# A change to a kernel

A Trainium2 kernel in raw Bass. Each change is traced through the code before it is run; then its result is given, and at the end why.

## The inputs

From the reference program:

~~~python
kernel_name = 'mk_seq_postln_d1_jaxref_r8_ee95e3'
~~~

The reference program's inputs, by name, type and shape:

~~~text
L0_attn_x: float32 [32, 256, 128]
L0_attn_ln_l_g: float32 [128]
L0_attn_ln_l_b: float32 [128]
L0_attn_ln_g_g: float32 [128]
L0_attn_ln_g_b: float32 [128]
L0_attn_wl_in: float32 [384, 128]
L0_attn_bl_in: float32 [384]
L0_attn_wl_out: float32 [128, 128]
L0_attn_bl_out: float32 [128]
L0_attn_wg_in: float32 [384, 128]
L0_attn_bg_in: float32 [384]
L0_attn_wg_out: float32 [128, 128]
L0_attn_bg_out: float32 [128]
L0_ffn_Wg: float32 [128, 8]
L0_ffn_W1: float32 [8, 128, 512]
L0_ffn_b1: float32 [8, 512]
L0_ffn_W2: float32 [8, 512, 128]
L0_ffn_b2: float32 [8, 128]
~~~

## The kernel

This version passes the check below. Parts that the changes do not touch are left out, as marked.

~~~python
from contextlib import ExitStack
import concourse.bass as bass
from concourse import mybir
F32 = mybir.dt.float32
BF16 = mybir.dt.bfloat16
U32 = mybir.dt.uint32
ALU = mybir.AluOpType
ACT = mybir.ActivationFunctionType
AX = mybir.AxisListType.X
P = 128
B, S, D = 32, 256, 128
T = B * S
# ... lines 13 to 16 left out
PAIR = 2 * S
LPAIR = B * LW // PAIR
NPAIR = LPAIR + T // PAIR
LU = 2 * LPAIR
U = LU + B
AHEAD = 2
LEAD = 10
TERMS = 6
STACK = TERMS * DH
HALF = 64
MASKROW = STACK
NBLK = S // LW
MAXROW = MASKROW + NBLK
KMAX = MAXROW
KEXP = MAXROW + 3
E, F = 8, 512
FT = F // P
CAP = T // E
# ... lines 35 to 40 stand in the diff
def wait(eng, sem, value):
    if value > 0:
        eng.wait_ge(sem, value)
hold = wait
class Chain:
    def __init__(self, sem, steps):
        self.sem, self.steps, self.base, self.k = sem, steps, 0, 0
    def start(self, n):
        self.base, self.k = n * self.steps, 0
    def link(self, eng, ins):
        ins.then_inc(self.sem, 1)
        self.k += 1
        eng.wait_ge(self.sem, self.base + self.k)
    def end(self):
        assert self.k == self.steps, (self.k, self.steps)
def rows(ap, start, count):
    return ap[bass.ds(start, count)]
def is_local(u):
    return u < LU
def there(u):
    return 0 <= u < U
def routes(u):
    return LU <= u < U
def batch(u):
    return u - LU
def build(nc, x, wqkv, bqk, bv_row, ln_cols, wo, bo_row, wg, w1, b1, w2, b2,
          eye_in, tri_in, blockq_in, blockk_in, tokid_in, slot_in, prio_in, out):
    ctx = ExitStack()
    with ctx:
        def sb(name, shape, dt=F32):
            return ctx.enter_context(nc.sbuf_tensor(name, shape, dt))
        c = dict(
            ident=sb("ident", [P, P]), ident_bf=sb("ident_bf", [P, P], BF16), tri=sb("tri", [P, P]),
# ... lines 74 to 76 left out
            tokid=sb("tokid", [P, 2]), slot0=sb("slot0", [P, 2, E]), prio=sb("prio", [P, 2, E]), base=sb("base", [P, 2, E]),
            empty=sb("empty", [P, ROW]))
        q_stack = nc.dram_tensor("q_stack", [NPAIR, P, TERMS, PAIR], BF16, kind="Internal").ap()
        k_stack = nc.dram_tensor("k_stack", [NPAIR, P, TERMS, PAIR], BF16, kind="Internal").ap()
        x_local = nc.dram_tensor("x_local", [B, LW, D], F32, kind="Internal").ap()
        routed = nc.dram_tensor("routed", [T, ROW], F32, kind="Internal").ap()
        needed_first = dict(ident=eye_in, wqkv=wqkv, ln=ln_cols, bqk=bqk)
        needed_later = dict(bv=bv_row, wo=wo, bo=bo_row, tri=tri_in, wg=wg, tokid=tokid_in, slot0=slot_in, prio=prio_in)
        layer(nc, ctx, c, x, needed_first, needed_later, blockq_in, blockk_in, q_stack, k_stack, x_local, routed, out,
              (w1, b1, w2, b2))
def layer(nc, ctx, c, x, needed_first, needed_later, blockq_in, blockk_in, q_stack, k_stack, x_local, routed, out,
          expert_weights):
    def sb(name, shape, dt=F32):
        return ctx.enter_context(nc.sbuf_tensor(name, shape, dt))
    def ps(name, shape):
        return ctx.enter_context(nc.psum_tensor(name, shape, F32))
    def sem(name):
        return ctx.enter_context(nc.semaphore(name))
# ... lines 95 to 116 left out
    prob = sb("prob", [P, 8, 2 * 2 * S])
    mx = sb("mx", [P, 2, 2, NH])
    mrest = sb("mrest", [P, 2, 2, 8])
    mpart = sb("mpart", [P, 2, 2, 2, 3, 4], BF16)
    mT = sb("mT", [24, 2, S], BF16)
    oT = sb("oT", [P, 2 * S])
    rden = sb("rden", [P, 4, 8])
    oN = sb("oN", [P, 2, D])
    turned_T = sb("turned_T", [P, 2 * S])
    xr = sb("xr", [P, 2, 2, D])
    y = sb("y", [P, 2, 2, D])
    stats = sb("stats", [P, 2, 6])
# ... lines 129 to 137 stand in the diff
    gsum = sb("gsum", [P, 2])
    pri = sb("pri", [P, 2, E])
    pmax = sb("pmax", [P, 2])
    mask = sb("mask", [P, 2, E], BF16)
    count = sb("count", [P, 3, E])
    loc = sb("loc", [P, 2, 2, E])
    beyond = sb("beyond", [P, 2, E])
    place = sb("place", [P, 2, E])
    locslot = sb("locslot", [P, 2, E])
    slot = sb("slot", [P, 3, 2], U32)
    ps_b = ps("ps_b", [P, 2, 2 * S])
    ps_a = ps("ps_a", [P, 3, 2 * S])
    ps_o = ps("ps_o", [P, 2 * S])
    ps_m = ps("ps_m", [P, 2 * S])
    ps_f = ps("ps_f", [P, PAIR])
    ps_m_bf = ps_m[:].bitcast(BF16)
    first_loaded = sem("first_loaded")
    later_loaded = sem("later_loaded")
# ... lines 156 to 202 left out
    oN_turned = sem("oN_turned")
    turned_copied = sem("turned_copied")
    projected = sem("projected")
    xr_ready = sem("xr_ready")
    y_ready = sem("y_ready")
    y_stored = [sem("y_stored0"), sem("y_stored1")]
    split_chain = Chain(sem("split_chain"), 3)
    rden_ready = sem("rden_ready")
    stats_taken = sem("stats_taken")
    stats_ready = sem("stats_ready")
    dev_chain = Chain(sem("dev_chain"), 2)
# ... lines 214 to 219 stand in the diff
    x1_turned = sem("x1_turned")
    logits_ready = sem("logits_ready")
    logits_read = sem("logits_read")
    gexp_ready = sem("gexp_ready")
    mask_ready = sem("mask_ready")
    gate_ready = sem("gate_ready")
    counted = sem("counted")
    counts_copied = sem("counts_copied")
    lmax_ready = sem("lmax_ready")
    pri_ready = sem("pri_ready")
    pmax_ready = sem("pmax_ready")
    gsum_ready = sem("gsum_ready")
    place_chain = Chain(sem("place_chain"), 4)
    places_ready = sem("places_ready")
# ... lines 234 to 240 stand in the diff
    def x_count(p):
        return sum(64 if kind(n) else 16 for n in range(p % 3, p + 1, 3))
    def first_pair(s):
        return s // 2 + AHEAD if s % 2 == 0 and s // 2 + AHEAD < NPAIR else None
    def second_pair(s):
        return s // 2 + AHEAD if s % 2 == 1 and s // 2 + AHEAD < NPAIR else None
    def banks(p):
        if p < AHEAD:
            return dict(x=ps_f[:], q=ps_b[:, 0], k=ps_b[:, 1], v=ps_a[:, 2])
        return dict(x=ps_f[:], q=ps_f[:], k=ps_f[:], v=ps_f[:])
    @block.sync
    def _(sp):
        def load_x(p):
# ... lines 254 to 259 left out
            else:
                sp.dma_start(xt[:, b], rows(x_t, 4 * (p - LPAIR), 4).rearrange("t p d -> p t d")).then_inc(x_loaded[b], 16)
        def store_stacks(p):
            sp.wait_ge(part2_ready, p + 1)
            for s, stack in enumerate((q_stack, k_stack)):
                for k, (t0, n) in enumerate(((0, 3), (3, 2), (5, 1))):
                    if s == 0:
                        src = part[:, p % 2, 0, k:k + 1, :].to_broadcast([P, n, PAIR])
# ... lines 268 to 270 left out
        def place_mask():
            sp.wait_ge(stacks_cleared, 2)
            sp.wait_ge(mask_cast, 2)
            for e in range(2):
                for dst, src in ((qs, block_qb), (ks, block_kb)):
                    at = HALF * e + MASKROW
                    sp.dma_start(dst[at:at + NBLK].rearrange("p b g n -> p (b g) n"),
                                 src[:].unsqueeze(1).to_broadcast([NBLK, 3 * NH // 2, S])).then_inc(mask_placed, 16)
        def load_stack(u):
# ... lines 280 to 284 left out
            if LU <= u < LU + 3:
                for e in range(2):
                    at = HALF * e + MASKROW
                    sp.dma_start(qs[at:at + NBLK, b],
                                 nomask[:].to_broadcast([NBLK, NH // 2, S])).then_inc(stack_loaded[b], 16)
# ... lines 290 to 293 left out
        def load_xr(u):
# ... lines 295 to 300 left out
            if u == LU:
                sp.wait_ge(y_stored[0], 32)
            if u == LU + 3:
                sp.wait_ge(y_stored[0], 64)
                sp.wait_ge(y_stored[1], 64)
            at = batch(u)
            sp.dma_start(xr[0:LW, h, 0], x_local[at]).then_inc(xr_loaded[h], 16)
            sp.dma_start(xr[LW:P, h, 0], x[at, LW:P, :]).then_inc(xr_loaded[h], 16)
            sp.dma_start(xr[:, h, 1], x[at, P:S, :]).then_inc(xr_loaded[h], 16)
        def place_max(u, half):
            sp.wait_ge(mT_ready, 2 * u + half + 1)
            for e in range(2):
                at = HALF * e + MAXROW
                sp.dma_start(qs[at:at + 3, u % 3, 4 * half:4 * half + 4, :],
                             mT[12 * e:12 * e + 12, half, :]).then_inc(max_rows[half], 16)
        def store_y(u):
            sp.wait_ge(y_ready, u + 1)
            for t in range(2):
                sp.dma_start(x_local[8 * u + 4 * t:8 * u + 4 * t + 4],
                             y[:, u % 2, t]).then_inc(y_stored[u % 2], 16)
        def clear_routed(u):
            sp.wait_ge(constants_set, 1)
            for k in range(2):
# ... lines 324 to 333 stand in the diff
                load_stack(u + 2)
            if there(u):
# ... lines 336 to 343 stand in the diff
                store_y(u - 2)
            if there(u + 1):
                place_max(u + 1, 0)
            if p is not None and p + 2 < NPAIR:
                load_x(p + 2)
            if u % 2 == 1 and (u + 1) // 2 + 1 < NPAIR:
                store_stacks((u + 1) // 2 + 1)
            if LU - 1 <= u < LU + 3:
                clear_routed(u)
            if u == LU + 3:
# ... lines 354 to 367 left out
    def _(pe):
        def turn_x(p, half):
# ... lines 370 to 374 left out
            for t in (2 * half, 2 * half + 1):
                last = nc.tensor.transpose(banks(p)["x"][:, t * P:(t + 1) * P], xh[:, p % 2, t], c["ident"][:])
# ... lines 377 to 405 left out
        def fold_bv():
            pe.wait_ge(bv_ordered, 1)
            for k in range(2):
                last = nc.tensor.transpose(ps_m[:, k * D:(k + 1) * D], bv_turned[:, k], c["ident"][:])
            last.then_inc(bv_is_turned, 1)
            pe.wait_ge(bv_col_ready, 1)
            pe.wait_ge(later_loaded, 16 * len(needed_later))
            for k in range(2):
                last = nc.tensor.matmul(ps_m[:, k * D:(k + 1) * D], bv_col[:, k * D:(k + 1) * D], c["wo"][:, k],
                                        start=True, stop=True)
            last.then_inc(bv_projected, 1)
        def max_pass(u, hp, e, qt):
            b = u % 3
            if hp == 0 and e == 0 and qt == 0:
                extra = 0 if u < LU else 32
# ... lines 421 to 424 left out
            if qt == 0:
# ... lines 426 to 428 left out
            keys = slice(qt * P, (qt + 1) * P) if is_local(u) else slice(0, S)
            half = slice(HALF * e, HALF * e + KMAX)
            ins = nc.tensor.matmul(ps_a[:, n % 3, qt * S:qt * S + keys.stop - keys.start],
                                   qs[half, b, hp, qt * P:(qt + 1) * P],
                                   ks[half, b, hp, keys], start=True, stop=True)
            if qt == 1:
                ins.then_inc(max_scores, 1)
        def exp_pass(u, hp, e, kt):
# ... lines 437 to 443 left out
            queries = slice(kt * P, (kt + 1) * P) if is_local(u) else slice(0, S)
            half = slice(HALF * e, HALF * e + KEXP)
            ins = nc.tensor.matmul(ps_b[:, 1 - e, kt * n:(kt + 1) * n],
# ... lines 447 to 457 left out
        def p_v(u, q, kt):
# ... lines 459 to 465 left out
            for j in range(4):
                hp, e = 2 * q + j // 2, j % 2
                at = (1 - e) * 2 * n + kt * n
                last = nc.tensor.matmul(ps_o[32 * j:32 * j + 32, col:col + n],
                                        vp[:, u % 6, kt, 4 * q + j, :],
                                        prob[:, hp, at:at + n],
# ... lines 472 to 474 left out
        def turn_max(u, half):
            pe.wait_ge(max_split, 2 * u + half + 1)
            for qt in range(2):
                last = nc.tensor.transpose(ps_m_bf[0:24, qt * P:(qt + 1) * P],
                                           mpart[:, half, qt].rearrange("p e a g -> p (e a g)"), c["ident_bf"][:])
            last.then_inc(max_turned, 1)
        def turn_o(u):
            pe.wait_ge(oT_ready, u + 1)
            for qt in range(2):
                for g in range(2):
                    last = nc.tensor.transpose(ps_m[:, (2 * qt + g) * P:(2 * qt + g + 1) * P],
                                               oT[:, g * S + qt * P:g * S + (qt + 1) * P], c["ident"][:])
            last.then_inc(o_turned, 1)
        def turn_oN(u):
            pe.wait_ge(o_normed, u + 1)
            for qt in range(2):
                last = nc.tensor.transpose(ps_m[:, qt * P:(qt + 1) * P], oN[:, qt], c["ident"][:])
            last.then_inc(oN_turned, 1)
        def project(u):
            pe.wait_ge(turned_copied, u + 1)
            for qt in range(2):
                last = nc.tensor.matmul(ps_m[:, qt * D:(qt + 1) * D], turned_T[:, qt * P:(qt + 1) * P],
                                        c["wo"][:, 1 if is_local(u) else 0], start=True, stop=True)
            last.then_inc(projected, 1)
# ... lines 499 to 505 stand in the diff
            for qt in range(2):
                last = nc.tensor.matmul(ps_m[:, S + qt * E:S + (qt + 1) * E], turned_T[:, S + qt * P:S + (qt + 1) * P],
                                        c["wg"][:], start=True, stop=True)
            last.then_inc(logits_ready, 1)
        def count_tokens(u):
            pe.wait_ge(mask_ready, batch(u) + 1)
            nc.tensor.matmul(ps_m[:, 0:2 * E], c["tri_bf"][:], mask[:].rearrange("p t e -> p (t e)"), start=True, stop=False)
            nc.tensor.matmul(ps_m[:, E:2 * E], c["ones_bf"][:], mask[:, 0], start=False, stop=True)
            nc.tensor.matmul(ps_m[:, 2 * E:3 * E], c["ones_bf"][:], mask[:, 0], start=True, stop=False)
            nc.tensor.matmul(ps_m[:, 2 * E:3 * E], c["ones_bf"][:], mask[:, 1], start=False, stop=True).then_inc(counted, 1)
        def fill(u, hp):
            first, second = first_pair(u), second_pair(u)
            if hp == 0:
                if there(u - 1):
                    p_v(u - 1, 3, 0)
                if there(u):
                    pe.wait_ge(mT_ready, 2 * u + 1)
                    wait(pe, y_ready, u - 1)
                    if routes(u - 3):
                        pe.wait_ge(logits_read, batch(u - 3) + 1)
                    turn_max(u, 1)
            if hp == 1:
                if there(u - 1):
                    p_v(u - 1, 3, 1)
                if routes(u - 3):
# ... lines 531 to 538 left out
            if hp == 2:
# ... lines 540 to 542 left out
                if there(u - 1):
                    if routes(u - 3):
                        pe.wait_ge(counts_copied, batch(u - 3) + 1)
# ... lines 546 to 559 left out
            if hp == 4:
# ... lines 561 to 564 left out
                elif not there(u - 1) and routes(u - 3):
                    pe.wait_ge(counts_copied, batch(u - 3) + 1)
                if there(u - 1):
                    turn_oN(u - 1)
                if routes(u - 2):
# ... lines 570 to 572 left out
            if hp == 5:
                if there(u):
                    p_v(u, 1, 0)
                if routes(u - 2):
# ... lines 577 to 615 left out
    def _(act):
        def scale_shift(p):
# ... lines 618 to 620 left out
            nc.scalar.activation(xg[:], banks(p)["x"], ACT.Identity, scale=c["ln"][:, k:k + 1],
                                 bias=c["ln"][:, k + 1:k + 2]).then_inc(xg_ready, 1)
        def first_part_q(p):
            act.wait_ge(projected_q, p + 1)
            wait(act, stack_stored[p % 2], 96 * (p // 2))
            nc.scalar.activation(part[:, p % 2, 0, 0], banks(p)["q"], ACT.Identity,
                                 bias=bq_scaled[:, kind(p):kind(p) + 1]).then_inc(part0_q, 1)
        def first_part_k(p):
            act.wait_ge(projected_k, p + 1)
            nc.scalar.activation(part[:, p % 2, 1, 0], banks(p)["k"], ACT.Identity,
                                 bias=c["bqk"][:, kind(p), 1:2]).then_inc(part0_k, 1)
# ... lines 632 to 646 left out
        def copy_bv():
            act.wait_ge(later_loaded, 16 * len(needed_later))
            act.wait_ge(bv_is_turned, 1)
            nc.scalar.copy(bv_col[:], ps_m[:, 0:2 * D]).then_inc(bv_col_ready, 1)
        def exponential(u, hp):
            wait(act, pv_done, 4 * u + hp // 2 - 3)
            n = 2 * (P if is_local(u) else S)
            for half in range(2):
                act.wait_ge(scores, 16 * u + 2 * hp + half + 1)
                nc.scalar.activation(prob[:, hp, half * n:(half + 1) * n], ps_b[:, half, 0:n], ACT.Exp).then_inc(exp_done, 1)
# ... lines 657 to 659 left out
            nc.scalar.copy(mT[:, half, :], ps_m_bf[0:24, 0:S]).then_inc(mT_ready, 1)
        def copy_o(u):
            act.wait_ge(pv_done, 4 * u + 4)
            wait(act, o_turned, u)
            nc.scalar.copy(oT[:], ps_o[:]).then_inc(oT_ready, 1)
        def copy_turned(u):
            first, end = (0 if there(u - 1) else S), (2 * S if routes(u - 2) else S)
            if there(u - 1):
                act.wait_ge(oN_turned, u)
                wait(act, projected, u - 1)
            if routes(u - 2):
# ... lines 671 to 689 stand in the diff
            wait(act, gate_ready, g)
            nc.scalar.activation(gexp[:], shifted[:], ACT.Exp).then_inc(gexp_ready, 1)
        def copy_counts(u):
            g = batch(u)
            act.wait_ge(counted, g + 1)
            wait(act, place_chain.sem, place_chain.steps * g)
            nc.scalar.copy(count[:].rearrange("p a e -> p (a e)"), ps_m[:, 0:3 * E]).then_inc(counts_copied, 1)
        def step(u):
            first, second = first_pair(u), second_pair(u)
            if there(u):
                exponential(u, 0)
# ... lines 701 to 705 left out
            if routes(u - 3):
                copy_counts(u - 3)
            if there(u - 1):
                copy_o(u - 1)
            if there(u):
                exponential(u, 2)
            if first is not None:
                scale_shift(first)
            if second is not None:
                second_part(second)
            if there(u):
                exponential(u, 3)
            if there(u + 1):
# ... lines 719 to 726 stand in the diff
                copy_turned(u)
            if first is not None:
                first_part_q(first)
            if second is not None:
# ... lines 731 to 738 stand in the diff
            if routes(u - 2):
                gate_exp(u - 2)
        act.dma_start(block_q[:], blockq_in).then_inc(mask_loaded, 16)
        act.dma_start(block_k[:], blockk_in).then_inc(mask_loaded, 16)
        for name, src in needed_first.items():
            act.dma_start(c[name][:], src).then_inc(first_loaded, 16)
        for name, src in needed_later.items():
            act.dma_start(c[name][:], src).then_inc(later_loaded, 16)
        act.wait_ge(pow_set, 1)
        nc.scalar.activation(warm[:], c["powm"][:], ACT.Exp)
        act.wait_ge(first_loaded, 16 * len(needed_first))
        act.wait_ge(scaled, 1)
        for p in range(AHEAD):
            scale_shift(p)
            first_part_q(p)
            first_part_k(p)
            second_part(p)
# ... lines 756 to 763 stand in the diff
        tail.scalar(act)
    @block.vector
    def _(dve):
        def input_stats(p, tiles):
            if tiles[0] == 0:
                dve.wait_ge(x_loaded[p % 3], x_count(p))
            for t in tiles:
                last = nc.vector.bn_stats(fstats[:, t], xt[:, p % 3, t])
            if tiles[-1] == 3:
                last.then_inc(fstats_taken, 1)
        def input_variance(p):
# ... lines 775 to 781 left out
            nc.vector.tensor_scalar(fveps[:], fmv[:, p % 2, :, 1], EPS, None, ALU.add).then_inc(fvar_ready, 1)
        def take_rest_q(p):
            dve.wait_ge(part0_q, p + 1)
            wait(dve, part2_ready, p)
            nc.vector.scalar_tensor_tensor(out=rest[:, 0], in0=banks(p)["q"], scalar=bq_scaled[:, kind(p):kind(p) + 1],
                                           in1=part[:, p % 2, 0, 0], op0=ALU.add, op1=ALU.subtract).then_inc(rest_q, 1)
        def take_rest_k(p):
            dve.wait_ge(part0_k, p + 1)
            wait(dve, part2_ready, p)
            nc.vector.scalar_tensor_tensor(out=rest[:, 1], in0=banks(p)["k"], scalar=c["bqk"][:, kind(p), 1:2],
                                           in1=part[:, p % 2, 1, 0], op0=ALU.add, op1=ALU.subtract).then_inc(rest_k, 1)
        def normalize_first(p):
            dve.wait_ge(frstd_ready, p + 1)
            for t in range(4):
                last = nc.vector.tensor_scalar(xh[:, p % 2, t], xt[:, p % 3, t], fmv[:, p % 2, t, 0:1],
                                               frstd[:, t:t + 1], ALU.subtract, ALU.mult)
# ... lines 798 to 803 left out
        def take_max(u, hp, e):
# ... lines 805 to 810 left out
            nc.vector.reduce_max(mx[:, u % 2, :, col],
                                 ps_a[:, n % 3].rearrange("p (t k) -> p t k", t=2)[:, :, 0:k], axis=AX).then_inc(max_done, 1)
        def add_residual(u):
            h = u % 2
            dve.wait_ge(projected, u + 1)
            if 2 <= u < LU + 2:
                dve.wait_ge(y_stored[h], 32 * (u // 2))
            dve.wait_ge(xr_ready, u + 1)
            nc.vector.tensor_tensor(y[:, h], ps_m[:, 0:2 * D].rearrange("p (t d) -> p t d", t=2), xr[:, h],
                                    ALU.add).then_inc(y_ready, 1)
# ... lines 821 to 825 left out
        def mean_variance(u):
            g = batch(u)
            dve.wait_ge(stats_taken, g + 1)
            wait(dve, x1_ready, g)
            for t in range(2):
                last = nc.vector.bn_aggr(mv[:, t], stats[:, t])
            last.then_inc(stats_ready, 1)
        turned = ps_m[:].rearrange("p (a g w) -> p a g w", a=4, w=16)
        def invert_denominators(u):
            dve.wait_ge(o_turned, u + 1)
            nc.vector.reciprocal(rden[:], turned[:, :, :, DH]).then_inc(rden_ready, 1)
        def norm_o(u):
            dve.wait_ge(rden_ready, u + 1)
            wait(dve, oN_turned, u)
            nc.vector.tensor_tensor(oN[:].rearrange("p t (g d) -> p (t g) d", d=DH).rearrange("p (a g) d -> p a g d", a=4),
                                    turned[:, :, :, 0:DH],
                                    rden[:].unsqueeze(3).to_broadcast([P, 4, 8, DH]), ALU.mult).then_inc(o_normed, 1)
        lg = ps_m[:, S:S + 2 * E].rearrange("p (t e) -> p t e", t=2)
        def logit_max(u):
            dve.wait_ge(logits_ready, batch(u) + 1)
            nc.vector.reduce_max(lmax[:], lg, axis=AX).then_inc(lmax_ready, 1)
        def shift_logits(u):
            g = batch(u)
            dve.wait_ge(lmax_ready, g + 1)
            nc.vector.tensor_tensor(shifted[:], lg, lmax[:].unsqueeze(2).to_broadcast([P, 2, E]),
                                    ALU.subtract).then_inc(logits_read, 1)
        def priorities(u):
            dve.wait_ge(logits_read, batch(u) + 1)
            nc.vector.scalar_tensor_tensor(out=pri[:], in0=shifted[:], scalar=0.0, in1=c["prio"][:],
                                           op0=ALU.is_ge, op1=ALU.mult).then_inc(pri_ready, 1)
        def top_priority(u):
            dve.wait_ge(pri_ready, batch(u) + 1)
            nc.vector.reduce_max(pmax[:], pri[:], axis=AX).then_inc(pmax_ready, 1)
        def expert_mask(u):
            g = batch(u)
            dve.wait_ge(pmax_ready, g + 1)
            wait(dve, places_ready, g)
            nc.vector.tensor_tensor(mask[:], pri[:], pmax[:].unsqueeze(2).to_broadcast([P, 2, E]),
                                    ALU.is_equal).then_inc(mask_ready, 1)
        def gate_sum(u):
            dve.wait_ge(gexp_ready, batch(u) + 1)
            nc.vector.reduce_sum(gsum[:], gexp[:], axis=AX).then_inc(gsum_ready, 1)
# ... lines 868 to 874 stand in the diff
            wait(dve, scattered[g % 3], 32 * (g // 3))
            nc.vector.reduce_max(slot[:, g % 3], locslot[:], axis=AX).then_inc(slot_ready, 1)
        def fill(u, hp, e):
            first, second = first_pair(u), second_pair(u)
            early = second + 2 if second is not None and second + 2 < NPAIR else None
            late = first + 1 if first is not None and AHEAD + 1 < first + 1 < NPAIR else None
            at = (hp, e)
            if at == (0, 0) and routes(u - 3):
                top_priority(u - 3)
            if at == (0, 1) and routes(u - 3):
                expert_mask(u - 3)
            if at == (1, 0) and routes(u - 3):
                gate_sum(u - 3)
            if at == (1, 1) and routes(u - 3):
                gate(u - 3)
            if at == (2, 0):
# ... lines 891 to 894 left out
            if at == (3, 0):
# ... lines 896 to 898 left out
            if at == (4, 0) and late is not None:
                input_variance(late)
            if at == (5, 0) and early is not None:
                input_stats(early, (0, 1))
            if at == (5, 1) and routes(u - 3):
                pick_slot(u - 3)
            if at == (6, 0) and first is not None:
                take_rest_q(first)
            if at == (6, 1):
                if there(u - 1):
                    add_residual(u - 1)
                if routes(u - 2):
                    logit_max(u - 2)
            if at == (7, 0):
                if routes(u - 2):
                    shift_logits(u - 2)
                if routes(u - 1):
                    statistics(u - 1)
            if at == (7, 1):
                if routes(u - 2):
                    priorities(u - 2)
                if routes(u - 1):
# ... lines 921 to 928 left out
        nc.vector.tensor_scalar(bq_scaled[:], c["bqk"][:, :, 0], SCALE, None, ALU.mult)
        nc.vector.tensor_scalar(c["wqkv"][:, :, 0:D], c["wqkv"][:, :, 0:D], SCALE, None, ALU.mult).then_inc(scaled, 1)
# ... lines 931 to 935 left out
        nc.vector.tensor_copy(c["ident_bf"][:], c["ident"][:])
# ... lines 937 to 947 left out
        nc.vector.memset(c["empty"][:, D + 1:ROW], NOWHERE).then_inc(constants_set, 1)
        dve.wait_ge(later_loaded, 16 * len(needed_later))
# ... lines 950 to 964 left out
        nc.vector.tensor_tensor(c["bo"][:], ps_m[:, 0:2 * D].rearrange("p (k d) -> p k d", k=2), c["bo"][:],
                                ALU.add).then_inc(bo_ready, 1)
# ... lines 967 to 978 left out
    def _(pool):
# ... lines 980 to 983 left out
        def normalize_input(p):
            pool.wait_ge(frstd_ready, p + 1)
            wait(pool, xT_ready, p - 1)
            for t in range(4):
                last = nc.gpsimd.tensor_scalar(xh[:, p % 2, t], xt[:, p % 3, t], fmv[:, p % 2, t, 0:1],
                                               frstd[:, t:t + 1], ALU.subtract, ALU.mult)
# ... lines 990 to 995 left out
        def split_max(u, half):
# ... lines 997 to 1001 left out
            split_chain.link(pool, nc.gpsimd.tensor_copy(part[:, :, :, 0], src))
            split_chain.link(pool, nc.gpsimd.tensor_tensor(r, src, part[:, :, :, 0], ALU.subtract))
            split_chain.link(pool, nc.gpsimd.tensor_copy(part[:, :, :, 1], r))
            split_chain.end()
            nc.gpsimd.tensor_tensor(part[:, :, :, 2], r, part[:, :, :, 1], ALU.subtract).then_inc(max_split, 1)
        def bias_residual(u):
            h = u % 2
            if is_local(u):
                pool.wait_ge(xr_loaded[h], 32 * (u // 2 + 1))
            else:
                pool.wait_ge(xr_loaded[h], 32 * LU // 2 + 48 * (batch(u) // 2 + 1))
            if u == 0:
                pool.wait_ge(bo_ready, 1)
            nc.gpsimd.tensor_tensor(xr[:, h], xr[:, h], c["bo"][:, 1 if is_local(u) else 0].unsqueeze(1).to_broadcast([P, 2, D]),
                                    ALU.add).then_inc(xr_ready, 1)
# ... lines 1017 to 1037 stand in the diff
            g = batch(u)
            pool.wait_ge(counts_copied, g + 1)
            if g == 0:
                pool.wait_ge(bv_ordered, 1)
            b = c["base"]
            place_chain.start(g)
            place_chain.link(pool, nc.gpsimd.tensor_tensor(loc[:], count[:, 0:2].unsqueeze(1).to_broadcast([P, 2, 2, E]),
                                                           b[:].unsqueeze(2).to_broadcast([P, 2, 2, E]), ALU.add))
            place_chain.link(pool, nc.gpsimd.tensor_scalar(beyond[:], loc[:, 0], CAP + 0.5, NOWHERE, ALU.is_gt, ALU.mult))
            place_chain.link(pool, nc.gpsimd.tensor_tensor(place[:], loc[:, 1], beyond[:], ALU.add))
            nc.gpsimd.tensor_tensor(locslot[:], place[:], mask[:], ALU.mult).then_inc(places_ready, 1)
            place_chain.link(pool, nc.gpsimd.tensor_tensor(b[:], b[:], count[:, 2:3].to_broadcast([P, 2, E]), ALU.add))
            place_chain.end()
        def scatter(u):
            g = batch(u)
            if g == 0:
# ... lines 1054 to 1066 stand in the diff
            if there(u + 1):
                split_max(u + 1, 0)
            if there(u - 1):
                bias_residual(u - 1)
            if routes(u - 3):
                queue_places(u - 3)
            if first is not None and first + 1 < NPAIR:
                input_deviation(first + 1)
                normalize_input(first + 1)
            if second is not None:
                third_part(second)
            if there(u + 1):
                split_max(u + 1, 1)
            if routes(u - 3):
# ... lines 1081 to 1097 left out
def experts(nc, ctx, c, weights, routed, out, routed_scattered, default_stored, lent):
# ... lines 1099 to 1101 left out
    def sb(name, shape, dt=F32):
        return ctx.enter_context(nc.sbuf_tensor(name, shape, dt))
    def sem(name):
        return ctx.enter_context(nc.semaphore(name))
    w1_sb = sb("w1_sb", [P, 2, F])
    w2_sb = sb("w2_sb", [P, 2, FT, D])
    b1_sb = sb("b1_sb", [P, 2, FT])
    b2_sb = sb("b2_sb", [P, 2, D])
    rows_sb = sb("rows_sb", [P, 4, CT, ROW])
    xT = sb("xT", [P, 2, CH])
    xb = sb("xb", [P, 2, CT, D])
    z = sb("z", [P, 2, CT, D])
    stats = sb("e_stats", [P, CT, 6])
    mv = sb("e_mv", [P, 2, CT, 2])
    quarter = sb("e_quarter", [P, 2, CT])
    root = sb("e_root", [P, 2, CT])
    inverse = sb("e_inverse", [P, 2, CT])
    other = sb("e_other", [P, 2, CT])
    sd = sb("e_sd", [P, 2, CT])
    rstd = sb("e_rstd", [P, 2, CT])
    set_root = sb("set_root", [P, 8])
# ... lines 1123 to 1128 stand in the diff
    rows_turned = sem("rows_turned")
    xT_ready = sem("e_xT_ready")
    hidden = sem("hidden")
    hT_ready = sem("hT_ready")
    y_ready = sem("e_y_ready")
    y_read = sem("e_y_read")
    xb_ready = sem("xb_ready")
    stats_taken = sem("e_stats_taken")
    var_ready = sem("e_var_ready")
    z_stats = sem("z_stats")
    root_ready = sem("root_ready")
    newton_chain = Chain(sem("newton_chain"), 3)
    rstd_ready = sem("e_rstd_ready")
    res_ready = sem("res_ready")
    scattered = [sem(f"e_scattered{h}") for h in range(4)]
# ... lines 1144 to 1147 left out
    def load_w(sp, e, ie, he):
        wait(sp, y_read, 2 * e - 2)
        sp.dma_start(w1_sb[:, he], rows(w1, e, 1).rearrange("o k f -> (o k) f")).then_inc(w_loaded[he], 16)
        sp.dma_start(w2_sb[:, he], rows(w2, e, 1).rearrange("o (g p) d -> p (o g) d", p=P)).then_inc(w_loaded[he], 16)
        sp.dma_start(b1_sb[:, he], rows(b1, e, 1).rearrange("o p g -> (o p) g")).then_inc(w_loaded[he], 16)
        sp.dma_start(b2_sb[:, he], rows(b2, e, 1).to_broadcast([P, D])).then_inc(w_loaded[he], 16)
    def first_weights(sp):
        load_w(sp, 0, 0, 0)
        load_w(sp, 1, 0, 1)
    def sync(sp):
        def load_rows(k, h):
            wait(sp, z_stats, k - 3)
            sp.dma_start(rows_sb[:, h], rows(routed_t, CT * k, CT).rearrange("t p r -> p t r")).then_inc(rows_loaded[h], 16)
        def step(k, i, h, last):
            if not (last and h > 0):
                load_rows(k + 3, (h + 3) % 4)
            if h % 2 == 1 and not last:
                load_w(sp, 2 * i + h // 2 + 2, i + 1, h // 2)
        for h in range(3):
# ... lines 1167 to 1172 stand in the diff
            pe.wait_ge(rows_loaded[h], 16 * (ih + 1))
            wait(pe, xT_ready, k)
            for t in range(CT):
                last = nc.tensor.transpose(ps_x[:, t * P:(t + 1) * P], rows_sb[:, h, t, 0:D], c["ident"][:])
            last.then_inc(rows_turned, 1)
        def up(k, hk, ie, he):
            pe.wait_ge(xT_ready, k + 1)
            pe.wait_ge(w_loaded[he], 64 * (ie + 1))
            for f in range(FT):
                wait(pe, hT_ready, FT * (k - 1) + f + 1)
                nc.tensor.matmul(ps_h[f], w1_sb[:, he, f * P:(f + 1) * P], xT[:, hk],
                                 start=True, stop=True).then_inc(hidden, 1)
        def down_tiles(bank, he, hk, tiles):
            for t in tiles:
                for f in range(FT):
                    last = nc.tensor.matmul(ps_y[:, bank, t * D:(t + 1) * D], hT[:, hk, f, t * P:(t + 1) * P],
                                            w2_sb[:, he, f], start=(f == 0), stop=(f == FT - 1))
            last.then_inc(y_ready, 1)
        def down(k, he, hk):
            pe.wait_ge(hT_ready, FT * (k + 1))
# ... lines 1193 to 1212 left out
    def scalar(act):
        def copy_x(k, hk):
            act.wait_ge(rows_turned, k + 1)
            wait(act, hidden, FT * (k - 1))
            nc.scalar.copy(xT[:, hk], ps_x[:]).then_inc(xT_ready, 1)
# ... lines 1218 to 1220 left out
        def relu(k, he, hk):
            wait(act, y_ready, k - 1)
            for f in range(FT):
                if k == LASTK and f == 0:
                    take_root(k - 2, hk, 0, CT)
                if 2 <= k < LASTK and f == FT - 1:
                    take_root(k - 2, hk, 0, CT)
                if k == LASTK and f == FT - 1:
                    take_root(k - 1, 1 - hk, 0, CT)
                act.wait_ge(hidden, FT * k + f + 1)
                nc.scalar.activation(hT[:, hk, f], ps_h[f], ACT.Relu, bias=b1_sb[:, he, f:f + 1]).then_inc(hT_ready, 1)
        def step(k, i, h, last):
            if not (last and h == 3):
                relu(k + 1, ((h + 1) // 2) % 2, (h + 1) % 2)
            if not (last and h >= 2):
                copy_x(k + 2, h % 2)
            if k == LASTK:
                take_root(LASTK, h % 2, 0, 2)
                take_root(LASTK + 1, h % 2, 2, 4)
        nc.scalar.activation(set_root[:], c["tri"][:, P - 8:P], ACT.Sqrt)
        copy_x(0, 0)
        copy_x(1, 1)
# ... lines 1243 to 1248 stand in the diff
            for t in range(CT):
                ins = nc.vector.scalar_tensor_tensor(out=xb[:, hk, t], in0=b2_sb[:, he], scalar=rows_sb[:, h, t, D:D + 1],
                                                     in1=rows_sb[:, h, t, 0:D], op0=ALU.mult, op1=ALU.add)
            ins.then_inc(xb_ready, 1)
            wait(dve, scattered[h], 16 * CT * i)
            nc.vector.tensor_copy(dest[:, h], rows_sb[:, h, :, D + 1])
        def weigh(n, bank, hk, h, tiles):
            dve.wait_ge(xb_ready, min(n, LASTK) + 1)
            dve.wait_ge(y_ready, n + 1)
            for t in tiles:
                ins = nc.vector.scalar_tensor_tensor(out=z[:, hk, t], in0=ps_y[:, bank, t * D:(t + 1) * D],
                                                     scalar=rows_sb[:, h, t, D:D + 1], in1=xb[:, hk, t],
                                                     op0=ALU.mult, op1=ALU.add)
# ... lines 1262 to 1267 left out
            for t in tiles:
                ins = nc.vector.bn_aggr(mv[:, hk, t], stats[:, t])
# ... lines 1270 to 1272 left out
            nc.vector.tensor_scalar(quarter[:, hk, a:b], mv[:, hk, a:b, 1], EPS, 0.25, ALU.add, ALU.mult).then_inc(z_stats, 1)
        def deviation(n, hk, tiles):
# ... lines 1275 to 1277 left out
            newton_chain.link(dve, nc.vector.reciprocal(inverse[:, hk, a:b], root[:, hk, a:b]))
            newton_chain.link(dve, nc.vector.tensor_tensor(other[:, hk, a:b], quarter[:, hk, a:b], inverse[:, hk, a:b], ALU.mult))
            newton_chain.link(dve, nc.vector.tensor_tensor(sd[:, hk, a:b], other[:, hk, a:b], root[:, hk, a:b], ALU.add))
            newton_chain.end()
            nc.vector.reciprocal(rstd[:, hk, a:b], sd[:, hk, a:b]).then_inc(rstd_ready, 1)
        def normalize(n, hk, h, tiles):
            dve.wait_ge(rstd_ready, n + 1)
            for t in tiles:
                nc.vector.tensor_scalar(res[:, h, t], z[:, hk, t], mv[:, hk, t, 0:1], rstd[:, hk, t:t + 1],
                                        ALU.subtract, ALU.mult).then_inc(res_ready, 1)
        def step(k, i, h, last):
            hk = h % 2
            if k == 0:
                residual(0, 0, 0, 0, 0, 0)
            if k == LASTK:
                weigh(LASTK, hk, hk, h, (0, 1))
                deviation(LASTK, hk, (0, 1))
                normalize(LASTK, hk, h, (0, 1))
                weigh(LASTK + 1, 1 - hk, hk, h, (2, 3))
                deviation(LASTK + 1, hk, (2, 3))
                normalize(LASTK + 1, hk, h, (2, 3))
            else:
                weigh(k, hk, hk, h, range(CT))
                n = k + 1
# ... lines 1302 to 1307 stand in the diff
            hold(pool, res_ready, CT * k + t + 1)
            pool.indirect_dma_start(out=out_rows, out_offset=bass.IndirectOffsetOnAxis(ap=dest[:, h, t:t + 1], axis=0),
                                    in_=res[:, h, t], in_offset=None, bounds_check=T - 1,
                                    oob_is_err=False).then_inc(scattered[h], 16)
# ... lines 1312 to 1318 stand in the diff
    return Programs(first_weights, sync, tensor, scalar, vector, gpsimd)
def kernel(**inputs):
    import numpy as np
    import concourse.bacc as bacc
    from concourse.bass_utils import run_bass_kernel_spmd
    a = {k.removeprefix("L0_attn_").removeprefix("L0_ffn_"): np.asarray(v) for k, v in inputs.items()}
    f32 = np.float32
    def both(g, l, axis=1):
        return np.ascontiguousarray(np.stack([g, l], axis=axis))
    def head_order(w):
        return w.reshape(2, 2, 4, DH, D).transpose(0, 2, 1, 3, 4).reshape(D, D)
# ... lines 1330 to 1333 left out
    arrays = {
        "x": a["x"],
        "wqkv": both(a["wg_in"].T, a["wl_in"].T),
        "bqk": both(a["bg_in"][:2 * D].reshape(2, D).T, a["bl_in"][:2 * D].reshape(2, D).T),
        "bv_row": spread(np.stack([a["bg_in"][2 * D:], a["bl_in"][2 * D:]])),
        "ln_cols": np.stack([a["ln_g_g"], a["ln_g_b"], a["ln_l_g"], a["ln_l_b"]], axis=1),
        "wo": both(head_order(a["wg_out"].T), head_order(a["wl_out"].T)),
# ... lines 1341 to 1343 left out
        "b1": a["b1"].reshape(E, FT, P).transpose(0, 2, 1),
# ... lines 1345 to 1357 left out
    out = nc.dram_tensor("out", (B, S, D), F32, kind="ExternalOutput").ap()
# ... lines 1359 to 1361 left out
~~~

## The check

Each version is built for the chip and then run in the instruction-level simulator with its race detector on. The run must end, and the outputs must be finite and agree with the reference within bounds. A version can fail by a data race, a semaphore race, a deadlock, NaN or inf, wrong values, a read of memory that it has not written, or a refusal by the build. The simulator fills memory that was never written with NaN and refuses most reads of bytes that still belong to an earlier tile. The race detector takes semaphore waits and drains, with what follows from them, as order. Queue order serves between TensorE's matmuls and transposes, except in the row-tile case below; on another engine it does not order a compute instruction's write after an earlier compute instruction's read, whatever the distance. It also counts as data races, when nothing orders them, two engines on one PSUM bank and 32-partition quadrant, reads included; two matmuls from different row tiles of one tiling mode into one bank and quadrant; and two Pool instructions in which different Q7 cores both read or both write the same 16 partitions, the cores being counted from each operand's start partition. A wait on an engine's compute instruction covers its earlier compute instructions. Most reads of SBUF or PSUM bytes last written under another tensor's name are refused, padding included.

## Change 1, to the kernel above

~~~diff
--- before.py
+++ after.py
@@ -35,6 +35,7 @@
 ROW = D + 2
 TWO_MINUS_ONES = -(1 + 0xBF80 / 2 ** 23)
 NOWHERE = float(2 * T)
+KEPT = 4
 CH = 512
 NCH = T // CH
 CT = CH // P
@@ -129,9 +130,8 @@
     mv = sb("mv", [P, 2, 2])
     veps = sb("veps", [P, 2, 2])
     rstd = sb("rstd", [P, 2, 2])
-    scale2 = sb("scale2", [P, 2])
-    row = sb("row", [P, 3, 2, ROW])
-    o1 = sb("o1", [P, 2, D])
+    scale2 = sb("scale2", [P, B, 2])
+    row = sb("row", [P, B, 2, ROW])
     lmax = sb("lmax", [P, 2])
     shifted = sb("shifted", [P, 2, E])
     gexp = sb("gexp", [P, 2, E])
@@ -214,6 +214,7 @@
     rstd_ready = sem("rstd_ready")
     rstd2_ready = sem("rstd2_ready")
     x1_ready = sem("x1_ready")
+    number_chain = Chain(sem("number_chain"), 5)
     row_numbered = sem("row_numbered")
     o1_ready = sem("o1_ready")
     o1_stored = sem("o1_stored")
@@ -234,7 +235,8 @@
     slot_ready = sem("slot_ready")
     scattered = [sem("scattered0"), sem("scattered1"), sem("scattered2")]
     tail = experts(nc, ctx, c, expert_weights, routed, out, scattered, o1_stored,
-                   dict(hT=prob, ps_h=[ps_b[:, 0], ps_b[:, 1], ps_a[:, 2], ps_f[:]], ps_y=ps_a, ps_x=ps_o))
+                   dict(hT=prob, row=row, scale2=scale2, rstd2_ready=rstd2_ready, x1_ready=x1_ready, o1_ready=o1_ready,
+                        ps_h=[ps_b[:, 0], ps_b[:, 1], ps_a[:, 2], ps_f[:]], ps_y=ps_a, ps_x=ps_o))
     block = ctx.enter_context(nc.Block(no_gpsimd_drain=True))
     def kind(p):
         return 1 if p < LPAIR else 0
@@ -324,10 +326,6 @@
                 first = (2 * (u - LU + 1) + k) * (T // 8)
                 sp.dma_start(routed[first:first + T // 8].rearrange("(t p) r -> p t r", p=P),
                              c["empty"][:].unsqueeze(1).to_broadcast([P, T // P // 8, ROW])).then_inc(routed_cleared, 16)
-        def store_o1(u):
-            g = batch(u)
-            sp.wait_ge(o1_ready, g + 1)
-            sp.dma_start(rows(out, g, 1).rearrange("o (t p) d -> p (o t) d", p=P), o1[:]).then_inc(o1_stored, 16)
         def step(u):
             p = first_pair(u)
             if u % 2 == 1 and there(u + 2):
@@ -336,8 +334,6 @@
                 place_max(u, 1)
             if u % 2 == 0 and there(u + 2):
                 load_stack(u + 2)
-            if routes(u - 3):
-                store_o1(u - 3)
             if there(u):
                 load_xr(u)
             if there(u - 2) and is_local(u - 2):
@@ -499,7 +495,7 @@
         def turn_x1(u):
             pe.wait_ge(x1_ready, batch(u) + 1)
             for qt in range(2):
-                last = nc.tensor.transpose(ps_m[:, S + qt * P:S + (qt + 1) * P], row[:, batch(u) % 3, qt, 0:D], c["ident"][:])
+                last = nc.tensor.transpose(ps_m[:, S + qt * P:S + (qt + 1) * P], row[:, batch(u), qt, 0:D], c["ident"][:])
             last.then_inc(x1_turned, 1)
         def logits(u):
             pe.wait_ge(turned_copied, u + 2)
@@ -671,19 +667,6 @@
                 act.wait_ge(x1_turned, batch(u - 2) + 1)
                 wait(act, logits_ready, batch(u - 2))
             nc.scalar.copy(turned_T[:, first:end], ps_m[:, first:end]).then_inc(turned_copied, 1)
-        def norm_again(u):
-            g = batch(u)
-            act.wait_ge(x1_ready, g + 1)
-            act.wait_ge(rstd2_ready, g + 1)
-            wait(act, o1_stored, 16 * g)
-            for t in range(2):
-                last = nc.scalar.activation(o1[:, t], row[:, g % 3, t, 0:D], ACT.Copy, scale=scale2[:, t:t + 1])
-            last.then_inc(o1_ready, 1)
-        def number_rows(g):
-            act.wait_ge(scattered[g % 3], 32 * (g // 3))
-            act.wait_ge(row_numbered, g)
-            tok = row[:, g % 3, :, D + 1]
-            nc.scalar.activation(tok, tok, ACT.Copy, bias=float(3 * S)).then_inc(row_numbered, 1)
         def gate_exp(u):
             g = batch(u)
             act.wait_ge(logits_read, g + 1)
@@ -719,8 +702,6 @@
                 copy_max(u + 1, 0)
             if second is not None:
                 place_v(second, 0)
-            if routes(u - 2) and batch(u - 2) >= 3:
-                number_rows(batch(u - 2))
             if there(u):
                 exponential(u, 4)
             if there(u - 1) or routes(u - 2):
@@ -731,8 +712,6 @@
                 place_v(second, 1)
             if there(u):
                 exponential(u, 5)
-            if routes(u - 2):
-                norm_again(u - 2)
             if there(u):
                 exponential(u, 6)
                 exponential(u, 7)
@@ -756,8 +735,6 @@
             place_v(p, 0)
             place_v(p, 1)
         copy_bv()
-        for g in range(3):
-            nc.scalar.activation(row[:, g, :, D + 1], c["tokid"][:], ACT.Copy, bias=float(g * S)).then_inc(row_numbered, 1)
         copy_max(0, 0)
         for u in range(U + 3):
             step(u)
@@ -868,7 +845,7 @@
         def gate(u):
             g = batch(u)
             dve.wait_ge(gsum_ready, g + 1)
-            nc.vector.reciprocal(row[:, g % 3, :, D], gsum[:]).then_inc(gate_ready, 1)
+            nc.vector.reciprocal(row[:, g, :, D], gsum[:]).then_inc(gate_ready, 1)
         def pick_slot(u):
             g = batch(u)
             dve.wait_ge(places_ready, g + 1)
@@ -1017,21 +994,19 @@
         def deviation(u):
             g = batch(u)
             pool.wait_ge(stats_ready, g + 1)
-            wait(pool, o1_ready, g)
             dev_chain.start(g)
             nc.gpsimd.tensor_scalar(veps[:, 0], mv[:, :, 1], EPS, None, ALU.add)
             dev_chain.link(pool, nc.gpsimd.tensor_scalar(veps[:, 1], mv[:, :, 1], 1.0 + EPS, EPS * EPS, ALU.mult, ALU.add))
             nc.gpsimd.tensor_tensor(rstd[:].rearrange("p a t -> p (a t)"), veps[:].rearrange("p a t -> p (a t)"),
                                     c["powm"][:, 0:4], ALU.pow).then_inc(rstd_ready, 1)
             pool.wait_ge(rstd_ready, g + 1)
-            dev_chain.link(pool, nc.gpsimd.tensor_tensor(scale2[:], rstd[:, 0], rstd[:, 1], ALU.mult))
-            nc.gpsimd.tensor_tensor(scale2[:], scale2[:], veps[:, 0], ALU.mult).then_inc(rstd2_ready, 1)
+            dev_chain.link(pool, nc.gpsimd.tensor_tensor(scale2[:, g], rstd[:, 0], rstd[:, 1], ALU.mult))
+            nc.gpsimd.tensor_tensor(scale2[:, g], scale2[:, g], veps[:, 0], ALU.mult).then_inc(rstd2_ready, 1)
             dev_chain.end()
         def norm_rows(u):
             g = batch(u)
-            wait(pool, scattered[g % 3], 32 * (g // 3))
             for t in range(2):
-                last = nc.gpsimd.tensor_scalar(row[:, g % 3, t, 0:D], y[:, u % 2, t], mv[:, t, 0:1], rstd[:, 0, t:t + 1],
+                last = nc.gpsimd.tensor_scalar(row[:, g, t, 0:D], y[:, u % 2, t], mv[:, t, 0:1], rstd[:, 0, t:t + 1],
                                                ALU.subtract, ALU.mult)
             last.then_inc(x1_ready, 1)
         def queue_places(u):
@@ -1054,13 +1029,25 @@
                 pool.wait_ge(routed_cleared, 16 * 8)
             pool.wait_ge(slot_ready, g + 1)
             pool.wait_ge(gate_ready, g + 1)
-            pool.wait_ge(row_numbered, g + 1)
+            pool.wait_ge(row_numbered, 1)
             for t in range(2):
                 pool.indirect_dma_start(out=routed, out_offset=bass.IndirectOffsetOnAxis(ap=slot[:, g % 3, t:t + 1], axis=0),
-                                        in_=row[:, g % 3, t, :], in_offset=None, bounds_check=T - 1,
+                                        in_=row[:, g, t, :], in_offset=None, bounds_check=T - 1,
                                         oob_is_err=False).then_inc(scattered[g % 3], 16)
+        def number_rows():
+            pool.wait_ge(later_loaded, 16 * len(needed_later))
+            number_chain.start(0)
+            number_chain.link(pool, nc.gpsimd.tensor_copy(row[:, 0, :, D + 1], c["tokid"][:]))
+            for n in (1, 2, 4, 8):
+                number_chain.link(pool, nc.gpsimd.tensor_scalar(row[:, n:2 * n, :, D + 1], row[:, 0:n, :, D + 1], float(n * S),
+                                                                None, ALU.add))
+            number_chain.end()
+            nc.gpsimd.tensor_scalar(row[:, 16:32, :, D + 1], row[:, 0:16, :, D + 1], float(16 * S),
+                                    None, ALU.add).then_inc(row_numbered, 1)
         def step(u):
             first, second = first_pair(u), second_pair(u)
+            if u == LU + 1:
+                number_rows()
             if routes(u - 2):
                 deviation(u - 2)
                 norm_rows(u - 2)
@@ -1123,6 +1110,10 @@
     res = sb("res", [P, 4, CT, D])
     dest = sb("dest", [P, 4, CT], U32)
     hT = lent["hT"][:].rearrange("p a b -> p (a b)")[:, 0:2 * FT * CH].rearrange("p (k f n) -> p k f n", k=2, f=FT)
+    o1 = lent["hT"][:].rearrange("p a b -> p (a b)")[:, 2 * FT * CH:4 * FT * CH].rearrange(
+        "p (k t d) -> p k t d", k=4, d=D)
+    x1, scale2 = lent["row"][:].rearrange("p g t r -> p (g t) r"), lent["scale2"][:].rearrange("p g t -> p (g t)")
+    rstd2_ready, x1_ready, o1_ready = lent["rstd2_ready"], lent["x1_ready"], lent["o1_ready"]
     ps_x, ps_h, ps_y = lent["ps_x"], lent["ps_h"], lent["ps_y"]
     w_loaded = [sem("w_loaded0"), sem("w_loaded1")]
     rows_loaded = [sem(f"rows_loaded{h}") for h in range(4)]
@@ -1167,6 +1158,10 @@
             sp.wait_ge(routed_scattered[h], 32 * len(range(h, B, 3)))
         for k in range(3):
             load_rows(k, k)
+        for n in range(B // KEPT):
+            sp.wait_ge(o1_ready, n + 1)
+            sp.dma_start(rows(out, KEPT * n, KEPT).rearrange("o (t p) d -> p (o t) d", p=P),
+                         o1[:, n % 4]).then_inc(default_stored, 16)
         steps(step)
     def tensor(pe):
         def turn(k, ih, h):
@@ -1243,6 +1238,14 @@
         relu(0, 0, 0)
         steps(step)
     def vector(dve):
+        def norm_again(n):
+            if n == 0:
+                dve.wait_ge(rstd2_ready, B)
+                dve.wait_ge(x1_ready, B)
+            wait(dve, default_stored, 16 * (n - 3))
+            at = slice(2 * KEPT * n, 2 * KEPT * (n + 1))
+            nc.vector.tensor_tensor(o1[:, n % 4], x1[:, at, 0:D], scale2[:, at].unsqueeze(2).to_broadcast([P, 2 * KEPT, D]),
+                                    ALU.mult).then_inc(o1_ready, 1)
         def residual(k, i, h, hk, ie, he):
             dve.wait_ge(rows_loaded[h], 16 * (i + 1))
             dve.wait_ge(w_loaded[he], 64 * (ie + 1))
@@ -1302,6 +1305,8 @@
                 residual(n, n // 4, n % 4, n % 2, n // 4, n % 4 // 2)
                 deviation(k, hk, range(CT))
                 normalize(k, hk, h, range(CT))
+        for n in range(B // KEPT):
+            norm_again(n)
         steps(step)
     def gpsimd(pool):
         def scatter(k, h, t):
@@ -1312,7 +1317,7 @@
         def step(k, i, h, last):
             for t in range(CT):
                 scatter(k, h, t)
-        pool.wait_ge(default_stored, 16 * B)
+        pool.wait_ge(default_stored, 16 * B // KEPT)
         steps(step)
         for h in range(4):
             hold(pool, scattered[h], 16 * CT * NCH // 4)
~~~

### Trace

1. Hunks, in order.
 - `KEPT = 4` is added.
 - `scale2` becomes [P, B, 2], `row` becomes [P, B, 2, ROW], and the `o1` tensor goes.
 - Semaphore `number_chain` has 5 steps.
 - `experts` receives `row`, `scale2` and three semaphores.
 - SP loses `store_o1`.
 - `turn_x1` and `gate` index `row` by g.
 - ACT loses `norm_again` and `number_rows`, with their waits.
 - Pool: `deviation` loses `wait(o1_ready, g)`, `norm_rows` loses its `scattered` wait, `scatter` waits for `row_numbered` 1, and `number_rows` is new at u = LU + 1.
 - Experts: `o1` lies in the second half of `prob`. SP stores 8 groups on `default_stored`, DVE computes them, and Pool waits for 16 * B // KEPT.

2. Space. `row` goes from 3*2*130*4 = 3120 to 32*2*130*4 = 33280 bytes per partition. `scale2` adds 248 and `o1` frees 1024, so the net is about 29 KiB. Several tensors are declared in omitted lines, so the total cannot be formed. It stays an open risk, not a finding.

3. The view of `prob`. `prob` holds 8*1024 = 8192 fp32 elements. hT takes 0:4096, since 2*FT*CH = 2*4*512. `o1` takes 4096:8192 as k=4, t=8, d=128, which is 4096 elements exactly. The two halves are disjoint, so `relu` writing hT on ACT does not touch `o1`.

4. Can DVE write `o1` while attention still uses `prob`? `norm_again(0)` waits for `x1_ready` 32. The last `norm_rows` follows `stats_ready`, `stats_taken`, `y_ready`, `projected` and `oT_ready`, and `copy_o` waits for `pv_done` at 4u + 4. PE's last reads, and through them ACT's exponentials, come before. This is ordered.

5. `deviation` without `o1_ready`. Does anything order its writes to `veps` and `rstd` after the reads in `deviation(g-1)` and `norm_rows(g-1)`, also on Pool? Queue order does not serve there. For g = 0 there is no predecessor. For g = 1, Pool waits for `stats_ready` 2, and `mean_variance` for g = 1 had `wait(dve, x1_ready, g)`, so `x1_ready` 1 was reached. That increment sits on the last instruction of `norm_rows(0)` and covers the earlier Pool ones, the second `scale2` operation included. For g = 31 the same holds with 31. For `veps` and `rstd` the line in `mean_variance` does the work of the removed wait; `scale2` now has its own `scale2[:, g]` for each batch.

6. `norm_rows` without `scattered`. Each g writes its own `row[:, g]`, once. The reuse that this wait guarded no longer exists. The rewrite of `slot[:, g % 3]` keeps its wait in `pick_slot`. `y[:, u % 2]` is rewritten by `add_residual(u + 2)`, which waits for `xr_ready` u + 3. Pool issues `bias_residual(u + 2)` in its step u + 3, after `norm_rows(u)` in step u + 2, so that wait covers the read.

7. `number_rows`. The copy plus n = 1, 2, 4, 8 make five links, matching `Chain(..., 5)`. n = 1 writes batch 1 from batch 0 plus 256. n = 8 writes 8:16 from 0:8 plus 2048. The last writes 16:32 plus 4096. Batch g thus gets tokid + 256g, as before. Every step waits for the previous one, and source and destination are disjoint. `later_loaded` covers `tokid`. `x_local` rows give LW = 32, so LU = 4: numbering falls at step 5 and the first scatter at step 7. `row_numbered` 1 is reached. Column D+1 is disjoint from D (`gate`) and 0:D (`norm_rows`).

8. Does `scatter` still follow `norm_rows(g)`? `gate_ready` follows `gexp_ready`, `logits_read`, `logits_ready`, `x1_turned` and `x1_ready`. Yes, so all 130 columns are written.

9. The removed ACT and SP waits. `gate_exp` still waits for `gate_ready`, and `copy_turned` for `x1_turned`, `logits_ready` and `projected`. The removed `store_o1(u-3)` preceded `load_xr(u)`. The latter needs `add_residual(u-2)`, which batch u-3 never guaranteed. Its own waits are in omitted lines.

10. `norm_again` operands. `x1[:, 8n:8n+8, 0:D]` is [P, 8, 128], `scale2[:, at]` is broadcast to it, and both are in SBUF on DVE, fp32. The value is the old Copy times scale. The output view `(o t)` merges, because o steps by 256 rows and t by 128. `rstd2_ready` reaches 32. The final Pool wait is 16*32//4 = 128 = 8 stores * 16, so scatters follow every default store.

11. Reuse of the four `o1` slots. DVE runs `wait(dve, default_stored, 16 * (n - 3))`. For n = 0 to 3 the value is at most 0, so no wait is issued: DVE raises `o1_ready` to 4 freely. SP runs `sp.wait_ge(o1_ready, n + 1)` and then a DMA with `.then_inc(default_stored, 16)`, and never waits for an earlier store. Stores 0 to 3 can therefore all be in flight on one semaphore.

12. n = 4 waits for `default_stored` 16, meaning that store 0 has finished reading `o1[:, 0]`. Is 16 only reachable by store 0? The Trainium skill's page on DMA says that a DMA's 16 increments come from engines that finish independently, that completion is not FIFO per issuing engine, and that with two DMAs in flight on one semaphore a wait can pass before the earlier one is done. It asks for one semaphore per in-flight slot. With 128 partitions k = 16, and nine increments of store 0 plus seven of store 1 give 16.

13. Does another wait close this? `norm_again(4)` has no other wait, and `o1_ready` says nothing of stores. For n = 5 the wait is 32, with stores 1 to 4 possibly open. For n = 7 it is 64, with the same ambiguity. Before the change ACT waited for `o1_stored` 16*g ahead of every write, so only one store was open and the count was unambiguous. Other rings here use split semaphores (`rows_loaded` four, `y_stored` two, `scattered` three). The wait at n = 4 can be met by different increments. The overwrite of `o1[:, 0]` against the read by store 0 is its consequence.

14. Deadlock: SP issues its loads and then the 8 stores, DVE advances on stores, and Pool waits for 128. There is no cycle.

15. Weighing. The first fault met is the DVE wait on `default_stored` at n = 4, which the increments of stores 0 to 3 can satisfy in any mixture on any schedule with several stores open. It should be reported as a semaphore race, with a data race on `o1` as the second reading. The unsummed SBUF total is a smaller risk of a build refusal. Numbering, `deviation` and the `prob` view look sound.

Verdict before the run: it fails with a semaphore race (chance of passing: 8 in 100).

### Result

The version failed with a semaphore race.

~~~text
SemaphoreRace: DVE (I-13393) waits for semaphore $174 o1_stored >= 16, which can be met by SP (I-841) (incremented it to 16) and also by SP (I-847) (incremented it to 64): on hardware the wait may pass after either.
~~~

## Trying a fix

Steps 11 to 13 already found this. DVE's wait for `o1_stored` >= 16 is `norm_again(4)`; SP I-841, which reaches 16, is likely store 0, and SP I-847, which reaches 64, is likely store 3. Each of the four `o1` slots needs its own completion semaphore.

~~~diff
--- before.py
+++ after.py
@@ -218,5 +218,5 @@
     row_numbered = sem("row_numbered")
     o1_ready = sem("o1_ready")
-    o1_stored = sem("o1_stored")
+    o1_stored = [sem(f"o1_stored{n}") for n in range(4)]
     x1_turned = sem("x1_turned")
     logits_ready = sem("logits_ready")
@@ -1162,5 +1162,5 @@
             sp.wait_ge(o1_ready, n + 1)
             sp.dma_start(rows(out, KEPT * n, KEPT).rearrange("o (t p) d -> p (o t) d", p=P),
-                         o1[:, n % 4]).then_inc(default_stored, 16)
+                         o1[:, n % 4]).then_inc(default_stored[n % 4], 16)
         steps(step)
     def tensor(pe):
@@ -1243,5 +1243,5 @@
                 dve.wait_ge(rstd2_ready, B)
                 dve.wait_ge(x1_ready, B)
-            wait(dve, default_stored, 16 * (n - 3))
+            wait(dve, default_stored[n % 4], 16 * (n // 4))
             at = slice(2 * KEPT * n, 2 * KEPT * (n + 1))
             nc.vector.tensor_tensor(o1[:, n % 4], x1[:, at, 0:D], scale2[:, at].unsqueeze(2).to_broadcast([P, 2 * KEPT, D]),
@@ -1318,5 +1318,6 @@
             for t in range(CT):
                 scatter(k, h, t)
-        pool.wait_ge(default_stored, 16 * B // KEPT)
+        for h in range(4):
+            pool.wait_ge(default_stored[h], 16 * B // KEPT // 4)
         steps(step)
         for h in range(4):
~~~

Only store n - 4 can supply the 16 that group n awaits: store n follows `o1_ready` n + 1, raised after that wait. Pool takes 32 from each of four semaphores, covering all 8 stores. Three more semaphores should fit. The remaining risks are an unprinted use of `o1_stored` as a single semaphore, or a fault of the change that the first message hid; both look small. Chance of passing: 90 in 100.

The patched version passed the check.

The pass confirms that, within the check, the wait for `o1_stored` is no longer ambiguous and no second fault was hidden; the patched version was not run on a chip. The patch cures the fault. Up to four stores can still be open, and Pool still waits for all 8 before its scatters, so neither an overlap nor a part of the change is given up. No printed line shows another place to mend.

## Why change 1 failed

The deciding rule is on the Trainium skill's DMA page: a DMA's engines finish independently, and DMAs in flight on one semaphore can fill each other's count. Before the change, `wait(act, o1_stored, 16 * g)` ahead of every write to `o1` kept one store open at a time.

By that page a chip could be harmed: DVE could overwrite `o1[:, 0]` while the first store still reads it, putting wrong default rows in `out` (not run).

The trace in hindsight. The verdict before the run was right, and for the right cause. Steps 11 to 13 decided it, and they hold.

Step 2 left the SBUF total open because declarations are left out. Its net of about 29 KiB recounts as 33280 - 3120 + 248 - 1024 = 29384 bytes. The pass of the patched version, which keeps those tensors, settles that the build accepts the space. It also supports steps 5 to 8 within the check. Step 9 says too broadly that the waits of `load_xr` are in omitted lines: its waits on `y_stored` are printed, but the lines that would order it after `add_residual(u-2)` are not.

To carry over. When a DMA that was waited for each time becomes a ring of several slots, count how many DMAs can be open on its semaphore at each wait. If more than one can be, a count below their full total does not say which slot is free. Give each slot its own semaphore, or order every DMA that the wait does not count after the wait or after the completion of the DMAs that it counts.
